# Rescheduling of the pick, one-hot and search slots, and moving the low half of the weights to another engine in the draining passes

A Trainium2 kernel in raw Bass, reviewed for correctness before it was run.

## The reference

~~~python
import numpy as np
import jax
import jax.numpy as jnp
def _softmax(x, axis=-1):
    return jax.nn.softmax(x, axis=axis)
def _gelu(x):
    return jax.nn.gelu(x, approximate=True)
def _silu(x):
    return jax.nn.silu(x)
def _sigmoid(x):
    return jax.nn.sigmoid(x)
def _layernorm(x, axis=-1, eps=1e-05):
    m = jnp.mean(x, axis=axis, keepdims=True)
    v = jnp.var(x, axis=axis, keepdims=True)
    return (x - m) / jnp.sqrt(v + eps)
def _scatter_add(tgt, idx, src, axis=0):
    return tgt.at[idx].add(src)
def _segment_sum(src, seg, n):
    return jax.ops.segment_sum(src, seg, n)
kernel_name = 'mk_xattn_ffn_d1_seqx_r4_dd2202'
def setup_inputs(seed: int=0):
    np.random.seed(seed)
    _w = jnp.asarray
    def _rec_inputs():
        import jax
        import jax.numpy as jnp
        _rk = jax.random.key(seed)
        x = -0.000125 + 0.9999 * jax.random.normal(jax.random.fold_in(_rk, 1), (16, 256, 256), jnp.float32)
        _lenS = 256 - jax.random.randint(jax.random.fold_in(_rk, 7), (16,), 0, max(1, 256 // 4) + 1, jnp.int32)
        _lenS2 = 256 - jax.random.randint(jax.random.fold_in(_rk, 8), (16,), 0, max(1, 256 // 4) + 1, jnp.int32)
        _ctx_1024P = jax.random.normal(jax.random.fold_in(_rk, 11), (16, 16, 256), jnp.float32)
        _ctx_1024c = jax.random.dirichlet(jax.random.fold_in(_rk, 511), 0.3 * jnp.ones((16,), jnp.float32), (16, 256))
        _ctx_1024t = jnp.einsum('bsk,bkd->bsd', _ctx_1024c, _ctx_1024P)
        _ctx_1024t = _ctx_1024t * jax.lax.rsqrt(jnp.mean(jnp.square(_ctx_1024t)) + 1e-12) * 0.953939
        ctx_1024 = -1.52775e-05 + 0.999936 * (_ctx_1024t + 0.3 * jax.random.normal(jax.random.fold_in(_rk, 611), (16, 256, 256), jnp.float32))
        return (x, ctx_1024)
    x, ctx_1024 = _rec_inputs()
    def _L0_xattn_setup():
        import jax, jax.numpy as jnp
        import numpy as np
        D_MODEL = 256
        HEAD_SIZE = 256
        CONTEXT_SIZE = 128
        key = jax.random.key(seed)
        kq, kk, kv, kwq, kwk, kwv = jax.random.split(key, 6)
        B, S = (64, 128)
        scale = 1.0 / np.sqrt(D_MODEL)
        return {'query': jax.random.normal(kq, (B, S, D_MODEL), dtype=jnp.float32), 'key': jax.random.normal(kk, (B, S, D_MODEL), dtype=jnp.float32), 'value': jax.random.normal(kv, (B, S, D_MODEL), dtype=jnp.float32), 'w_q': jax.random.normal(kwq, (D_MODEL, HEAD_SIZE), dtype=jnp.float32) * scale, 'w_k': jax.random.normal(kwk, (D_MODEL, HEAD_SIZE), dtype=jnp.float32) * scale, 'w_v': jax.random.normal(kwv, (D_MODEL, HEAD_SIZE), dtype=jnp.float32) * scale, 'mask': 1}
    _L0_xattn_all = _L0_xattn_setup()
    _L0_xattn_in = {k: v for k, v in _L0_xattn_all.items() if k in ('w_q', 'w_k', 'w_v')}
    del _L0_xattn_all
    def _L0_ffn_setup():
        import jax, jax.numpy as jnp
        import numpy as np
        B, T, D = (2, 256, 256)
        H, DK, K = (8, 128, 8)
        NKEYS = 64
        NEXP = NKEYS * NKEYS
        def _rmsnorm(x, w, eps=1e-06):
            inv = jax.lax.rsqrt(jnp.mean(x * x, axis=-1, keepdims=True) + eps)
            return x * inv * w
        key = jax.random.key(seed)
        ks = jax.random.split(key, 5)
        return {'x': jax.random.normal(ks[0], (B, T, D), jnp.float32), 'w_q': jax.random.normal(ks[1], (H * 2 * DK, D), jnp.float32) * 0.02, 'keys': jax.random.normal(ks[2], (H, NKEYS, 2, DK), jnp.float32) * 0.02, 'expert_down': jax.random.normal(ks[3], (NEXP, D), jnp.float32) * 0.02, 'expert_up': jax.random.normal(ks[4], (NEXP, D), jnp.float32) * 0.02, 'norm_w': jnp.ones((D,), jnp.float32)}
    _L0_ffn_all = _L0_ffn_setup()
    _L0_ffn_in = {k: v for k, v in _L0_ffn_all.items() if k in ('w_q', 'keys', 'expert_down', 'expert_up', 'norm_w')}
    del _L0_ffn_all
    return {'x': x, 'ctx_1024': ctx_1024, 'L0_xattn_w_q': _L0_xattn_in['w_q'], 'L0_xattn_w_k': _L0_xattn_in['w_k'], 'L0_xattn_w_v': _L0_xattn_in['w_v'], 'L0_ffn_w_q': _L0_ffn_in['w_q'], 'L0_ffn_keys': _L0_ffn_in['keys'], 'L0_ffn_expert_down': _L0_ffn_in['expert_down'], 'L0_ffn_expert_up': _L0_ffn_in['expert_up'], 'L0_ffn_norm_w': _L0_ffn_in['norm_w']}
def reference(x, ctx_1024, L0_xattn_w_q, L0_xattn_w_k, L0_xattn_w_v, L0_ffn_w_q, L0_ffn_keys, L0_ffn_expert_down, L0_ffn_expert_up, L0_ffn_norm_w):
    import jax
    import jax.numpy as jnp
    def _L0_xattn_ref(query, key, value, w_q, w_k, w_v, mask):
        import jax, jax.numpy as jnp
        import numpy as np
        D_MODEL = 256
        HEAD_SIZE = 256
        CONTEXT_SIZE = 128
        q = jnp.einsum('bsd,dh->bsh', query, w_q)
        k = jnp.einsum('bsd,dh->bsh', key, w_k)
        v = jnp.einsum('bsd,dh->bsh', value, w_v)
        scale = 1.0 / np.sqrt(query.shape[-1]).astype(np.float32)
        scores = jnp.einsum('bqh,bkh->bqk', q, k) * scale
        if mask:
            S = scores.shape[1]
            causal = jnp.tril(jnp.ones((S, S), dtype=bool))
            scores = jnp.where(causal, scores, -jnp.inf)
        attn = jax.nn.softmax(scores, axis=-1)
        out = jnp.einsum('bqk,bkh->bqh', attn, v)
        return out
    def _L0_ffn_ref(x, w_q, keys, expert_down, expert_up, norm_w):
        import jax, jax.numpy as jnp
        import numpy as np
        B, T, D = (2, 256, 256)
        H, DK, K = (8, 128, 8)
        NKEYS = 64
        NEXP = NKEYS * NKEYS
        def _rmsnorm(x, w, eps=1e-06):
            inv = jax.lax.rsqrt(jnp.mean(x * x, axis=-1, keepdims=True) + eps)
            return x * inv * w
        b, t, d = x.shape
        xn = _rmsnorm(x, norm_w)
        q = (xn @ w_q.T).reshape(b, t, H, 2, DK)
        sim1 = jnp.einsum('bthd,hkd->bthk', q[..., 0, :], keys[:, :, 0, :])
        sim2 = jnp.einsum('bthd,hkd->bthk', q[..., 1, :], keys[:, :, 1, :])
        s1, i1 = jax.lax.top_k(sim1, K)
        s2, i2 = jax.lax.top_k(sim2, K)
        all_idx = (i1[..., :, None] * NKEYS + i2[..., None, :]).reshape(b, t, H, K * K)
        all_sc = (s1[..., :, None] + s2[..., None, :]).reshape(b, t, H, K * K)
        fs, pk = jax.lax.top_k(all_sc, K)
        fi = jnp.take_along_axis(all_idx, pk, axis=-1)
        wd = expert_down[fi]
        wu = expert_up[fi]
        hidden = jax.nn.gelu(jnp.einsum('btd,bthkd->bthk', xn, wd), approximate=False)
        hidden = hidden * jax.nn.relu(fs)
        return jnp.einsum('bthk,bthkd->btd', hidden, wu)
    x = x + _L0_xattn_ref(_layernorm(x, axis=-1), ctx_1024, ctx_1024, L0_xattn_w_q, L0_xattn_w_k, L0_xattn_w_v, 1)
    x = x + _L0_ffn_ref(_layernorm(x, axis=-1), L0_ffn_w_q, L0_ffn_keys, L0_ffn_expert_down, L0_ffn_expert_up, L0_ffn_norm_w)
    return x
_drawn_inputs = setup_inputs
def setup_inputs(seed=0):
    import zlib
    import numpy as np
    out = dict(_drawn_inputs(seed))
    spreads = {'L0_ffn_norm_w': (1.0, 0.6)}
    factors = {'L0_ffn_w_q': 6.796,
     'L0_ffn_keys': 6.724,
     'L0_ffn_expert_down': 6.813,
     'L0_ffn_expert_up': 6.665}
    for name, (base, spread) in spreads.items():
        noise = np.random.default_rng([zlib.crc32(name.encode()), seed]).standard_normal(out[name].shape)
        drawn = base * np.exp(spread * noise) if base else spread * noise
        out[name] = jnp.asarray(drawn.astype(out[name].dtype))
    for name, factor in factors.items():
        out[name] = (out[name] * factor).astype(out[name].dtype)
    return out
~~~

## The kernel before

This version passed the check below.

Parts that the change does not touch are left out, as marked.

~~~python
from contextlib import ExitStack
import concourse.bass as bass
from concourse import mybir
def cross_attention_and_expert_ffn(
    nc: bass.Bass,
    x: bass.AP,
    ctx: bass.AP,
    attn_wq: bass.AP,
    attn_wk: bass.AP,
    attn_wv: bass.AP,
    ffn_wq: bass.AP,
    ffn_keys: bass.AP,
    expert_down: bass.AP,
    expert_up: bass.AP,
    norm_w: bass.AP,
    out: bass.AP,
):
    F32, F16 = mybir.dt.float32, mybir.dt.float16
    U16, I32 = mybir.dt.uint16, mybir.dt.int32
    ALU = mybir.AluOpType
    ACT = mybir.ActivationFunctionType
    X = mybir.AxisListType.X
    P = 128
    NBATCH, NTOK, D = x.shape
    NT = NTOK // P
    ND = D // P
    NHEAD, NKEY, _, DK = ffn_keys.shape
    K = 8
    NPICK = NHEAD * K
    NEXP = NKEY * NKEY
    NE = NEXP // P
    NPAIR = NE // 2
    NSIM = 2 * NHEAD * NKEY
    BANK = 512
    GT = 16
    HG = GT // 2
    NG = P // GT
    SLOTS = NPAIR
    TURN_AT, S_AT = 4, 7
    UP_AT = 5
    HOT_AT = (4, 6, 7, 8, 9, 10, 11, 12)
    FILLS = 12
    NEG = -3.0e38
    assert NT == 2 and ND == 2 and NPICK * 2 == P and NKEY * 2 == P and SLOTS == 2 * NG
    Z_SCALE = 2.0**10
    FULL = 2.0**14
    PICK_SCALE = 2.0**13
    HEADROOM = 2.0**-11
    ONE_OVER = 2130706432.0
    EXPONENT = 0x7F800000
    C_NORM, C_FRONT, C_SEARCH, C_PICK, C_HOT, C_FINAL = 16, 23, 64, 54, 16, 4
    es = ExitStack()
    with es:
        def sb(name, shape, dt=F32):
            return es.enter_context(nc.sbuf_tensor(name, shape, dt))
        def sem(name):
            return es.enter_context(nc.semaphore(name))
        down_t = sb("down_t", [P, 2, ND, NEXP], F16)
        up = sb("up", [P, NE, 2, D], F16)
        keys_q = sb("keys_q", [P, 2, ND, NSIM], F16)
        wqk = sb("wqk", [P, ND, D])
        wv = sb("wv", [P, ND, D])
# ... lines 63 to 112 left out
        gelu = sb("gelu", [P, 2, NTOK])
        w32 = sb("w32", [P, 2, 2, NTOK])
        w_hi = sb("w_hi", [P, 2, 2, NTOK], F16)
        w_lo = sb("w_lo", [P, 2, 2, NTOK], F16)
        down_in, up_in = s_all[:, 0, :, :], s_all[:, 1, :, :]
        spare = up[:, :, :, :].rearrange("p a b c -> p (a b c)").bitcast(F32)
# ... lines 119 to 122 left out
        attn_t = spare[:, 7168:8192].rearrange("p (w a d) -> p w a d", w=2, a=ND)
        norm_row = w32[:, 0, 0, :]
        keys_raw = sims[:]
        setup_room = w_lo[:, 1, :, :].rearrange("p e t -> p (e t)").bitcast(F32)
        norm_col, up_max, all_max = (setup_room[:, 2 * i : 2 * i + 2] for i in range(3))
        key_max, key_scale, key_exp, up_scale, up_exp = (setup_room[:, 6 + i : 7 + i] for i in range(5))
        row_max = w_lo[:, 0, 0, :].bitcast(F32)[:, 0:NE]
        row_scale = w_lo[:, 0, 1, :].bitcast(F32)[:, 0:NE]
        bank = [es.enter_context(nc.psum_tensor(f"bank{i}", [P, BANK], F32)) for i in range(8)]
        acc = bank[0:2]
# ... lines 133 to 191 left out
        w_ready = sem("w_ready")
        w_hi_ready = sem("w_hi_ready")
        w_lo_ready = sem("w_lo_ready")
        up_done = sem("up_done")
        dve_final = sem("dve_final")
        out_ready = sem("out_ready")
        out_stored = sem("out_stored")
        COPIES = ["ctx_t", "normed_t", "q_t", "v", "probs_t", "z_hi", "sim0", "sim1", "sim2", "sim3"]
        NCOPY = len(COPIES)
        def copy_no(b, name):
            return b * NCOPY + COPIES.index(name) + 1
        def after(eng, semaphore, count):
            if isinstance(count, int) and count <= 0:
                return
            eng.wait_ge(semaphore, count)
        def settle(eng):
            eng.sem_inc(settled, 1)
        class Steps:
            def __init__(self, eng, semaphore, start=0):
                self.eng, self.semaphore, self.start, self.n = eng, semaphore, start, 0
            def add(self, instruction):
                instruction.then_inc(self.semaphore, 1)
                self.n += 1
            def met(self):
                self.eng.wait_ge(self.semaphore, self.start + self.n)
            def link(self, instruction):
                self.add(instruction)
                self.met()
        STAGES = dict(front=(0, NBATCH), following=(0, NBATCH - 1), pick=(1, NBATCH + 1), dense=(2, NBATCH + 2),
                      tail=(3, NBATCH + 3))
        def passes(eng, body, extra=lambda it: None):
            def peeled(its):
                for it in its:
                    body(it, {s for s, (a, z) in STAGES.items() if a <= it < z})
                    extra(it)
            peeled(range(0, 3))
            with eng.Fori(3, NBATCH - 1) as it:
                body(it, set(STAGES))
            peeled(range(NBATCH - 1, NBATCH + 3))
        def lagged(stages, k, lag):
            return "dense" in stages if k >= lag else "tail" in stages
        def flat(t):
            return t.rearrange("p a d -> p (a d)")
        block = es.enter_context(nc.Block())
        @block.sync
        def _(sp):
            def weight(dst, src, semaphore):
                sp.dma_start(dst, src).then_inc(semaphore, 16)
            def halves(w):
                return w.rearrange("(a p) n -> p a n", p=P)
            weight(attn_in[:, 0], halves(attn_wq), attn_loaded)
            weight(attn_in[:, 1], halves(attn_wk), attn_loaded)
            sp.dma_start(x_in[:], x[0].rearrange("(t p) d -> p t d", p=P)).then_inc(x_loaded, 16)
            sp.dma_start(ctx_in[:], ctx[0].rearrange("(t p) d -> p t d", p=P)).then_inc(ctx_loaded, 16)
            weight(wv[:], halves(attn_wv), wv_loaded)
            kv = ffn_keys.rearrange("(g h) k s c -> (h k) s g c", h=2)
            for s in range(2):
                weight(keys_in[:, s], kv[:, s], keys_loaded)
            weight(ffn_wq_in, ffn_wq.rearrange("(g p) d -> p g d", p=P), keys_loaded)
            sp.dma_start(norm_col, norm_w.rearrange("(a p) -> p a", p=P),
                         allow_slow_non_contiguous=True).then_inc(keys_loaded, 16)
            weight(norm_row, norm_w.partition_broadcast(P), down_loaded)
            for w, src, semaphore in ((down_in, expert_down, down_loaded), (up_in, expert_up, up_loaded)):
# ... lines 255 to 257 left out
            def load_x(b):
                after(sp, x1_ready, b)
                sp.dma_start(x_in[:], x[b].rearrange("(t p) d -> p t d", p=P)).then_inc(x_loaded, 16)
            def load_ctx(b):
                after(sp, front_filled, (b - 1) * FILLS + 4 if not isinstance(b, int) or b > 0 else 0)
                sp.dma_start(ctx_in[:], ctx[b].rearrange("(t p) d -> p t d", p=P)).then_inc(ctx_loaded, 16)
            def body(it, stages):
                if "tail" in stages:
# ... lines 266 to 268 left out
                    ).then_inc(out_stored, 16)
                if "front" in stages and not (isinstance(it, int) and it == NBATCH - 1):
                    load_ctx(it + 1)
                    load_x(it + 1)
            for it in range(0, 3):
                body(it, {"front"})
            with sp.Fori(3, NBATCH - 1) as it:
                body(it, {"front", "tail"})
            for it in range(NBATCH - 1, NBATCH + 3):
                body(it, {"tail"})
            sp.wait_ge(out_stored, 16 * NBATCH)
        @block.gpsimd
        def _(pool):
            st = Steps(pool, setup_pool)
            st.add(nc.gpsimd.memset(ident[:], 0.0))
            st.add(nc.gpsimd.memset(ident16[:], 0.0))
            st.add(nc.gpsimd.memset(causal[:], 0.0))
            st.add(nc.gpsimd.memset(hot_b[:].rearrange("p a b c t -> p (a b c t)"), 0.0))
            st.add(nc.gpsimd.iota(col[:], [[1, P], [0, GT]], base=0, channel_multiplier=0,
                                  allow_small_or_imprecise_dtypes=True))
            st.met()
            for m in (ident, ident16):
                st.add(nc.gpsimd.affine_select(out=m[:], in_=m[:], compare_op=ALU.not_equal, fill=1.0, base=0,
                                               pattern=[[-1, P]], channel_multiplier=1))
            for c in (0, 2 * P):
                st.add(nc.gpsimd.affine_select(out=causal[:, c : c + P], in_=causal[:, c : c + P],
                                               compare_op=ALU.is_ge, fill=NEG, base=0,
                                               pattern=[[-1, P]], channel_multiplier=1))
            st.met()
            nc.gpsimd.memset(newton[:], 0.0).then_inc(consts, 1)
            rmax = bass.bass_isa.ReduceOp.max
            pool.wait_ge(key_max_ready, 1)
            nc.gpsimd.partition_all_reduce(key_scale, key_max, P, rmax).then_inc(key_max_shared, 1)
            pool.wait_ge(down_loaded, 16 * 3)
            nc.gpsimd.tensor_tensor(down_in, down_in, norm_row.unsqueeze(1).to_broadcast([P, NE, D]),
                                    ALU.mult).then_inc(down_normed, 1)
            pool.wait_ge(experts_max_ready, 1)
            nc.gpsimd.partition_all_reduce(all_max, up_max, P, rmax).then_inc(experts_max_shared, 1)
            pool.wait_ge(scales_ready, 1)
            nc.gpsimd.tensor_tensor(up_in, up_in, up_scale.unsqueeze(1).to_broadcast([P, NE, D]),
                                    ALU.mult).then_inc(up_scaled, 1)
            for i in range(NG):
                tiles = slice(i * NE // NG, (i + 1) * NE // NG)
                pool.wait_ge(up_hi_ready, i + 1)
                nc.gpsimd.tensor_tensor(up[:, tiles, 1, :], up_in[:, tiles], up[:, tiles, 0, :],
                                        ALU.subtract).then_inc(up_lo_ready, 1)
            def body(it, stages):
                for k in range(SLOTS):
                    n = (it - 2) * NPAIR + k
                    if "dense" in stages:
                        if k == 0:
                            pool.wait_ge(s_stored, (it - 1) * NG)
                        pool.wait_ge(gelu_ready, n + 1)
                        after(pool, w_lo_ready, n - 1)
                        after(pool, w_hi_ready, n - 1)
                        nc.gpsimd.tensor_tensor(w32[:, k % 2], gelu[:], s_all[:, it % 2, 2 * k : 2 * k + 2, :],
                                                ALU.mult).then_inc(w_ready, 1)
                    if lagged(stages, k, 1):
                        pool.wait_ge(w_hi_ready, n)
                        after(pool, up_done, n - 2)
                        nc.gpsimd.tensor_tensor(w_lo[:, (k - 1) % 2], w32[:, (k - 1) % 2], w_hi[:, (k - 1) % 2],
                                                ALU.subtract).then_inc(w_lo_ready, 1)
            passes(pool, body)
        @block.scalar
        def _(act):
            act.wait_ge(attn_turned, 1)
            for w in range(2):
                nc.scalar.activation(flat(attn_t[:, w]), bank[w][:], ACT.Copy).then_inc(attn_t_ready, 1)
            act.wait_ge(wqk_made, 1)
            nc.scalar.activation(flat(wqk[:]), bank[2][:], ACT.Copy, scale=float(D) ** -0.5).then_inc(wqk_ready, 1)
            act.wait_ge(keys_turned, 1)
            for s in range(2):
                nc.scalar.activation(keys_t[:, s], bank[4 + s][:], ACT.Copy).then_inc(keys_t_ready, 1)
            def copy(dst, src, **kw):
                nc.scalar.activation(dst, src, ACT.Copy, **kw).then_inc(copied, 1)
            def body(it, stages):
                for k in range(SLOTS):
                    n = (it - 2) * NPAIR + k
                    if "dense" in stages:
                        act.wait_ge(h_filled, n + 1)
                        after(act, w_ready, n)
                        for e in range(2):
                            g = nc.scalar.activation(gelu[:, e, :], h_ps[k % 2][:, e * NTOK : (e + 1) * NTOK],
                                                     ACT.Gelu, scale=gelu_scale[:, 2 * k + e : 2 * k + e + 1])
                        g.then_inc(gelu_ready, 1)
                    if lagged(stages, k, 1):
                        act.wait_ge(w_ready, n)
                        after(act, up_done, n - 2)
                        nc.scalar.activation(w_hi[:, (k - 1) % 2], w32[:, (k - 1) % 2], ACT.Copy).then_inc(w_hi_ready, 1)
                    if "pick" in stages:
                        b = it - 1
                        if S_AT <= k < S_AT + NG:
                            g = k - S_AT
                            if g == 0:
                                after(act, w_ready, (b - 1) * NPAIR)
                            act.wait_ge(s_filled, b * NG + g + 1)
                            tiles = s_all[:, (it + 1) % 2].rearrange("p j (t n) -> p t j n", t=NT)
                            for half in range(2):
                                at = g * GT + half * HG
                                s = nc.scalar.activation(
                                    tiles[:, :, :, at : at + HG],
                                    s_ps[half][:].rearrange("p (t j n) -> p t j n", t=NT, n=HG), ACT.Copy,
                                    scale=s_scale[:, 0:1])
                            s.then_inc(s_stored, 1)
                    if "front" in stages:
                        b = it
                        def filled(i):
                            act.wait_ge(front_filled, b * FILLS + i + 1)
                        if k == 0:
                            filled(0)
                            copy(flat(ctx_t[:]), f_ps[0][:])
                            filled(1)
                            copy(flat(normed_t[:]), f_ps[1][:])
                        if k == 1:
# ... lines 383 to 394 left out
                        if k == 7:
                            filled(7)
                            after(act, h_filled, (it - 2) * NPAIR)
                            copy(flat(z16[:, it % 3, 0]), f_ps[1][:])
                        if 8 <= k < 12:
                            i = k - 8
                            filled(8 + i)
                            after(act, sims_used, (b - 1) * NT + i // 2 + 1 if not isinstance(b, int) or b > 0 else 0)
                            copy(sims[:, i // 2, (i % 2) * BANK : (i % 2 + 1) * BANK], f_ps[i % 2][:])
                    if isinstance(it, int) and it == 1 and UP_AT <= k < UP_AT + NG:
                        i = k - UP_AT
                        tiles = slice(i * NE // NG, (i + 1) * NE // NG)
                        act.wait_ge(up_scaled, 1)
                        nc.scalar.activation(up[:, tiles, 0, :], up_in[:, tiles], ACT.Copy).then_inc(up_hi_ready, 1)
                    if "pick" in stages:
                        b = it - 1
                        if k == TURN_AT:
                            act.wait_ge(picks_turned, b + 1)
                            after(act, hot_ready, b * NG * NT)
                            nc.scalar.activation(picks_t[:].rearrange("p q t -> p (q t)"),
                                                 s_ps[0][:].bitcast(F16)[:, 0 : 4 * P], ACT.Copy).then_inc(picks_t_ready, 1)
            def experts(it):
                if it != 0:
                    return
                act.wait_ge(row_scale_ready, 1)
                for q in range(NE // 4 + 1):
# ... lines 421 to 432 left out
        def _(dve):
            st = Steps(dve, setup_dve)
            def ts(o, i, s1, s2, op0, op1=None):
                return nc.vector.tensor_scalar(o, i, s1, s2, op0, op1) if op1 is not None else nc.vector.tensor_scalar(
                    o, i, s1, s2, op0)
            def power_of_two(o, i, steps):
# ... lines 439 to 441 left out
            def keys():
# ... lines 443 to 449 left out
                nc.vector.tensor_reduce(key_max, flat(keys_raw), X, ALU.max,
                                        apply_absolute_value=True).then_inc(key_max_ready, 1)
                dve.wait_ge(key_max_shared, 1)
                st.link(ts(key_scale, key_scale, 1e-30, None, ALU.max))
# ... lines 454 to 456 left out
                st.link(nc.vector.tensor_copy(keys_q[:, 0], keys_raw))
                nc.vector.tensor_tensor(keys_q[:, 1], keys_raw, keys_q[:, 0], ALU.subtract).then_inc(keys_q_ready, 1)
            def down_scales():
                dve.wait_ge(down_normed, 1)
                st.link(nc.vector.tensor_reduce(row_max, down_in, X, ALU.max, apply_absolute_value=True))
                st.add(nc.vector.tensor_reduce(up_max[:, 0:1], row_max, X, ALU.max))
                st.link(ts(row_max, row_max, 1e-30, None, ALU.max))
# ... lines 464 to 472 left out
            def experts(it):
# ... lines 474 to 486 left out
                for g in range(NE * ND // 4):
# ... lines 488 to 490 left out
                    nc.vector.tensor_tensor(down_t[:, 1, a, cols], bank[g % 4][:], down_t[:, 0, a, cols],
                                            ALU.subtract).then_inc(down_lo_ready, 1)
            def normalise(src, steps, factor, eps, scale, ready):
                for t in range(NT):
# ... lines 495 to 512 left out
            def layernorm_x(b):
# ... lines 514 to 517 left out
                assert steps.n == C_NORM, steps.n
            def search(t, at, b):
                steps = Steps(dve, dve_search, b * C_SEARCH + (2 * t + at) * 2 * NHEAD)
                if not at:
                    dve.wait_ge(copied, copy_no(b, "sim1" if t == 0 else "sim3"))
                    if t == 0:
                        after(dve, picks_ready, b)
                else:
                    steps.met()
                settle(dve)
                for s in range(2):
                    for h in range(NHEAD):
                        c = (s * NHEAD + h) * NKEY
                        if at:
                            steps.add(nc.vector.max_index(top_at[:, s, t, h, :], top[:, s, t, h, :], sims[:, t, c : c + NKEY]))
                        else:
                            steps.add(nc.vector.max(top[:, s, t, h, :], sims[:, t, c : c + NKEY]))
                if at:
                    steps.met()
                    dve.sem_inc(sims_used, 1)
            def best_sums(b, pick):
                after(dve, s_filled, b * NG)
                pairs = [P, NT * NHEAD, K, K]
                side = lambda s: top[:, s].rearrange("p t h k -> p (t h) k")
# ... lines 542 to 566 left out
            def encode(b, it, pick):
# ... lines 568 to 586 left out
                pick.met()
                after(dve, picks_turned, b)
                def code(q):
                    return picks[:, q].rearrange("p t k -> p (t k)")
                pick.add(nc.vector.scalar_tensor_tensor(code(0), key2_low, float(NKEY), key_of[:, 0], ALU.mult, ALU.add))
                pick.add(nc.vector.tensor_copy(code(1), key2_high))
                pick.link(nc.vector.tensor_copy(code(2), weight))
                pick.link(nc.vector.tensor_tensor(code(3), weight, code(2), ALU.subtract))
                dve.sem_inc(picks_ready, 1)
            def one_hot(g, b, hot):
                if g == 0:
                    dve.wait_ge(picks_t_ready, b + 1)
                after(dve, s_filled, b * NG + g - 1)
                cols = slice(g * GT, (g + 1) * GT)
                hot.add(nc.vector.tensor_tensor(
                    hot_a[:, g % 2], picks_t[:, 0, cols].unsqueeze(1).to_broadcast([P, P, GT]), col[:], ALU.is_equal))
                after(dve, hot_ready, (b * NG + g) * NT)
                hot.add(nc.vector.tensor_tensor(
                    hot_j[:], picks_t[:, 1, cols].unsqueeze(1).to_broadcast([P, NE, GT]), col[:, 0:NE, :], ALU.is_equal))
                hot.met()
                for t in range(NT):
                    rows = slice(t * NPICK, (t + 1) * NPICK)
                    nc.vector.tensor_tensor(
                        hot_b[rows, g % 2, :, t * NE : (t + 1) * NE, :],
                        hot_j[rows].unsqueeze(1).to_broadcast([NPICK, 2, NE, GT]),
                        picks_t[rows, 2:4, cols].unsqueeze(2).to_broadcast([NPICK, 2, NE, GT]),
                        ALU.mult).then_inc(hot_ready, 1)
            def body(it, stages):
                front = Steps(dve, dve_front, it * C_FRONT)
                pick = Steps(dve, dve_pick, (it - 1) * C_PICK)
                hot = Steps(dve, dve_hot, (it - 1) * C_HOT)
                fin = Steps(dve, dve_final, (it - 3) * C_FINAL)
                for k in range(SLOTS):
                    if "pick" in stages:
                        b = it - 1
                        if k == 0:
                            best_sums(b, pick)
                        if k == 1:
                            find_ranks(pick)
                    if "tail" in stages and k == 2:
                        dve.wait_ge(up_done, (it - 2) * NPAIR)
                        for half in range(2):
                            for t in range(NT):
                                o = x1[:, it % 3, t, :]
                                fin.add(nc.vector.scalar_tensor_tensor(
                                    o, acc[t][:, half * D : (half + 1) * D], token_scale[:, it % 3, t : t + 1], o,
                                    ALU.mult, ALU.add))
                            fin.met()
                        dve.sem_inc(out_ready, 1)
                    if "pick" in stages and k == 2:
                        mark_ranks(pick)
                    if "front" in stages:
                        b = it
                        if k == 2:
                            dve.wait_ge(front_filled, b * FILLS + 4)
                            after(dve, front_filled, (b - 1) * FILLS + 6 if not isinstance(b, int) or b > 0 else 0)
                            front.link(nc.vector.tensor_tensor(probs, f_ps[0][:, 0 : 3 * P], causal[:], ALU.add))
                            front.add(nc.vector.tensor_reduce(neg_max[:, 0:1], probs[:, 0:P], X, ALU.max, negate=True))
                            front.link(nc.vector.tensor_reduce(neg_max[:, 1:2], probs[:, P : 3 * P], X, ALU.max,
                                                               negate=True))
                            dve.sem_inc(scores_masked, 1)
                    if "pick" in stages and k == 2:
                        encode(it - 1, it, pick)
                    if "pick" in stages and k == HOT_AT[0]:
                        one_hot(0, it - 1, hot)
                    if "front" in stages:
                        b = it
                        if k == 5:
                            dve.wait_ge(probs_ready, 2 * (b + 1))
                            front.link(nc.vector.reciprocal(inv_sum[:], row_sum[:]))
                            dve.wait_ge(front_filled, b * FILLS + 7)
                            after(dve, out_stored, (it - 2) * 16)
                            for t in range(NT):
                                front.add(nc.vector.scalar_tensor_tensor(
                                    x1[:, it % 3, t, :], f_ps[1][:, t * D : (t + 1) * D], inv_sum[:, t : t + 1],
                                    x_in[:, t, :], ALU.mult, ALU.add))
                            front.met()
                            dve.sem_inc(x1_ready, 1)
                            normalise(lambda t: x1[:, it % 3, t, :], front, 1.0 + 1e-6, 1e-11, Z_SCALE, z_ready)
                        if k == 7:
                            dve.wait_ge(copied, copy_no(b, "z_hi"))
                            after(dve, h_filled, (it - 2) * NPAIR)
                            nc.vector.tensor_tensor(flat(z16[:, it % 3, 1]), f_ps[1][:], flat(z16[:, it % 3, 0]),
                                                    ALU.subtract).then_inc(z_lo_ready, 1)
                        if isinstance(it, int) and it == 0 and k == 8:
                            down_scales()
                        if isinstance(it, int) and it == 0 and k == 12:
                            up_largest()
                        if k in (10, 11):
                            search(0, k == 11, b)
                        if k in (13, 14):
                            search(1, k == 14, b)
                    if "pick" in stages and k in HOT_AT[1:]:
                        one_hot(HOT_AT.index(k), it - 1, hot)
                    if "following" in stages and k == 12:
                        layernorm_x(it + 1)
                for name, steps, count, stage in (("front", front, C_FRONT, "front"), ("pick", pick, C_PICK, "pick"),
                                                  ("hot", hot, C_HOT, "pick"), ("final", fin, C_FINAL, "tail")):
                    assert steps.n == (count if stage in stages else 0), (name, steps.n)
            dve.wait_ge(consts, 1)
            layernorm_x(0)
            keys()
            passes(dve, body, experts)
        @block.tensor
        def _(pe):
            mm, turn = nc.tensor.matmul, nc.tensor.transpose
            pe.wait_ge(attn_loaded, 16 * 2)
            pe.wait_ge(consts, 1)
            for w in range(2):
                for a in range(ND):
                    for c in range(ND):
                        t = turn(bank[w][:, c * D + a * P : c * D + (a + 1) * P], attn_in[:, w, a, c * P : (c + 1) * P],
                                 ident[:])
# ... lines 700 to 713 left out
            for a in range(ND):
                for s in range(2):
                    for h in range(NHEAD):
                        t = mm(bank[2 * a + s][:, h * NKEY : (h + 1) * NKEY],
                               ffn_wq_in[:, 2 * h + s, a * P : (a + 1) * P], keys_t[:, s, h * NKEY : (h + 1) * NKEY],
                               start=True, stop=True)
            t.then_inc(keys_made, 1)
            pe.wait_ge(wv_loaded, 16)
            def experts(it):
                if it == 1:
                    pe.wait_ge(up_lo_ready, NG)
                if it != 0:
                    return
                pe.wait_ge(keys_raw_ready, 1)
                for g in range(NE * ND // 4):
                    a, q = g % ND, g // ND
                    pe.wait_ge(down_scaled, 4 * (q + 1))
                    after(pe, down_lo_ready, g - 3)
                    for i in range(4):
                        t = turn(bank[g % 4][:, i * P : (i + 1) * P], down_in[:, 4 * q + i, a * P : (a + 1) * P], ident[:])
                    t.then_inc(down_turned, 1)
                pe.wait_ge(down_lo_ready, NE * ND // 4)
            def body(it, stages):
                for k in range(SLOTS):
                    n = (it - 2) * NPAIR + k
                    if "dense" in stages:
                        if k == 0:
                            pe.wait_ge(z_lo_ready, it - 1)
                        after(pe, gelu_ready, n - 1)
                        for e in range(2):
                            j = 2 * k + e
                            terms = [(gp, zp, a) for gp, a in ((0, 0), (0, 1), (1, 0), (1, 1)) for zp in range(2 - gp)]
                            for i, (gp, zp, a) in enumerate(terms):
                                h = mm(h_ps[k % 2][:, e * NTOK : (e + 1) * NTOK], down_t[:, gp, a, j * P : (j + 1) * P],
                                       z16[:, (it + 1) % 3, zp, a, :], start=(i == 0), stop=(i == len(terms) - 1))
                        h.then_inc(h_filled, 1)
                    if "pick" in stages:
                        b = it - 1
                        if S_AT <= k < S_AT + NG:
                            g = k - S_AT
                            pe.wait_ge(hot_ready, (b * NG + g + 1) * NT)
                            if g == 0:
                                pe.wait_ge(picks_t_ready, b + 1)
                            else:
                                pe.wait_ge(s_stored, b * NG + g)
                            for i in range(GT):
                                o = s_ps[i // HG][:].rearrange("p (j t) -> p j t", t=HG)
                                for part in range(2):
                                    m = mm(o[:, :, i % HG], hot_a[:, g % 2, :, i], hot_b[:, g % 2, part, :, i],
                                           start=(part == 0), stop=(part == 1))
                            m.then_inc(s_filled, 1)
                    if "front" in stages:
                        front(it, k)
                    if lagged(stages, k, 2):
                        j = (k - 2) % NPAIR
                        pe.wait_ge(w_hi_ready, n - 1)
                        pe.wait_ge(w_lo_ready, n - 1)
                        if j == 0:
                            after(pe, out_ready, it - 2)
                        for t in range(NT):
                            for e in range(2):
                                cols = slice(t * P, (t + 1) * P)
                                mm(acc[t][:, 0 : 2 * D], w_hi[:, j % 2, e, cols],
                                   up[:, 2 * j + e].rearrange("p q d -> p (q d)"),
                                   start=(j == 0 and e == 0), stop=False)
                                u = mm(acc[t][:, 0:D], w_lo[:, j % 2, e, cols], up[:, 2 * j + e, 0, :],
                                       start=False, stop=(j == NPAIR - 1 and e == 1))
                        u.then_inc(up_done, 1)
                    if "front" in stages and k == 7:
                        pe.wait_ge(z_ready, NT * (it + 1))
                        turn_tiles(f_ps[1], normed)
                    if "pick" in stages:
                        b = it - 1
                        if k == TURN_AT:
                            pe.wait_ge(picks_ready, b + 1)
                            after(pe, s_stored, b * NG)
                            turned = s_ps[0][:].bitcast(F16)
                            for q in range(4):
# ... lines 792 to 802 left out
            def front(b, k):
                def from_(name):
                    pe.wait_ge(copied, copy_no(b, name))
                if k == 0:
                    pe.wait_ge(ctx_loaded, 16 * (b + 1))
                    after(pe, copied, copy_no(b - 1, "sim2") if not isinstance(b, int) or b > 0 else 0)
                    turn_tiles(f_ps[0], ctx_in)
                    pe.wait_ge(normed_ready, NT * (b + 1))
                    after(pe, copied, copy_no(b - 1, "sim3") if not isinstance(b, int) or b > 0 else 0)
                    turn_tiles(f_ps[1], normed)
                if k == 1:
# ... lines 814 to 844 left out
                if 8 <= k < 12:
                    i = k - 8
                    t, c = i // 2, i % 2
                    if i == 0:
                        if isinstance(b, int) and b == 0:
                            pe.wait_ge(keys_q_ready, 1)
                        from_("z_hi")
# ... lines 852 to 860 left out
_INS = ["x", "ctx_1024", "L0_xattn_w_q", "L0_xattn_w_k", "L0_xattn_w_v", "L0_ffn_w_q", "L0_ffn_keys",
        "L0_ffn_expert_down", "L0_ffn_expert_up", "L0_ffn_norm_w"]
def kernel(**inputs):
# ... lines 864 to 868 left out
    for name in _INS:
        a = np.ascontiguousarray(inputs[name])
        arrays[f"in_{name}"] = a
        args.append(nc.dram_tensor(f"in_{name}", a.shape, mybir.dt.from_np(a.dtype), kind="ExternalInput").ap())
    shape = arrays["in_x"].shape
    args.append(nc.dram_tensor("out_dram", shape, mybir.dt.float32, kind="ExternalOutput").ap())
# ... lines 875 to 877 left out
~~~

## The change

The change rebalances the sixteen slots of each pass. One-hot building and the score matmuls start a slot later for most groups, and the second top-k search moves to slots 14 and 15. In pass 1, where the expert tables are still being converted, all searches move to the end so that they do not hold up the one-hots. In the last two passes the Vector engine has little left to do, so it takes over the `w_lo` subtraction from GpSimd through a shared helper `low_part`, which shortens the drain.

~~~diff
--- before.py
+++ after.py
@@ -35,11 +35,12 @@
     GT = 16
     HG = GT // 2
     NG = P // GT
     SLOTS = NPAIR
-    TURN_AT, S_AT = 4, 7
+    TURN_AT = 4
+    S_AT = (7, 9, 10, 11, 12, 13, 14, 15)
     UP_AT = 5
-    HOT_AT = (4, 6, 7, 8, 9, 10, 11, 12)
+    HOT_AT = (4, 7, 8, 9, 10, 11, 12, 13)
     FILLS = 12
     NEG = -3.0e38
     assert NT == 2 and ND == 2 and NPICK * 2 == P and NKEY * 2 == P and SLOTS == 2 * NG
     Z_SCALE = 2.0**10
@@ -227,8 +228,16 @@
             peeled(range(0, 3))
             with eng.Fori(3, NBATCH - 1) as it:
                 body(it, set(STAGES))
             peeled(range(NBATCH - 1, NBATCH + 3))
+        def low_part(engine, eng, it, k):
+            n = (it - 2) * NPAIR + k
+            eng.wait_ge(w_hi_ready, n)
+            after(eng, up_done, n - 2)
+            engine.tensor_tensor(w_lo[:, (k - 1) % 2], w32[:, (k - 1) % 2], w_hi[:, (k - 1) % 2],
+                                 ALU.subtract).then_inc(w_lo_ready, 1)
+        def front_over(it):
+            return isinstance(it, int) and it > NBATCH
         def lagged(stages, k, lag):
             return "dense" in stages if k >= lag else "tail" in stages
         def flat(t):
             return t.rearrange("p a d -> p (a d)")
@@ -322,13 +331,10 @@
                         after(pool, w_lo_ready, n - 1)
                         after(pool, w_hi_ready, n - 1)
                         nc.gpsimd.tensor_tensor(w32[:, k % 2], gelu[:], s_all[:, it % 2, 2 * k : 2 * k + 2, :],
                                                 ALU.mult).then_inc(w_ready, 1)
-                    if lagged(stages, k, 1):
-                        pool.wait_ge(w_hi_ready, n)
-                        after(pool, up_done, n - 2)
-                        nc.gpsimd.tensor_tensor(w_lo[:, (k - 1) % 2], w32[:, (k - 1) % 2], w_hi[:, (k - 1) % 2],
-                                                ALU.subtract).then_inc(w_lo_ready, 1)
+                    if lagged(stages, k, 1) and not front_over(it):
+                        low_part(nc.gpsimd, pool, it, k)
             passes(pool, body)
         @block.scalar
         def _(act):
             act.wait_ge(attn_turned, 1)
@@ -356,10 +362,10 @@
                         after(act, up_done, n - 2)
                         nc.scalar.activation(w_hi[:, (k - 1) % 2], w32[:, (k - 1) % 2], ACT.Copy).then_inc(w_hi_ready, 1)
                     if "pick" in stages:
                         b = it - 1
-                        if S_AT <= k < S_AT + NG:
-                            g = k - S_AT
+                        if k in S_AT:
+                            g = S_AT.index(k)
                             if g == 0:
                                 after(act, w_ready, (b - 1) * NPAIR)
                             act.wait_ge(s_filled, b * NG + g + 1)
                             tiles = s_all[:, (it + 1) % 2].rearrange("p j (t n) -> p t j n", t=NT)
@@ -616,8 +622,10 @@
                 pick = Steps(dve, dve_pick, (it - 1) * C_PICK)
                 hot = Steps(dve, dve_hot, (it - 1) * C_HOT)
                 fin = Steps(dve, dve_final, (it - 3) * C_FINAL)
                 for k in range(SLOTS):
+                    if lagged(stages, k, 1) and front_over(it):
+                        low_part(nc.vector, dve, it, k)
                     if "pick" in stages:
                         b = it - 1
                         if k == 0:
                             best_sums(b, pick)
@@ -671,12 +679,16 @@
                         if isinstance(it, int) and it == 0 and k == 8:
                             down_scales()
                         if isinstance(it, int) and it == 0 and k == 12:
                             up_largest()
-                        if k in (10, 11):
-                            search(0, k == 11, b)
-                        if k in (13, 14):
-                            search(1, k == 14, b)
+                        first = 14 if isinstance(it, int) and it == 1 else 10
+                        if k in (first, first + 1):
+                            search(0, k == first + 1, b)
+                        if first == 14 and k == 15:
+                            search(1, False, b)
+                            search(1, True, b)
+                        if first == 10 and k in (14, 15):
+                            search(1, k == 15, b)
                     if "pick" in stages and k in HOT_AT[1:]:
                         one_hot(HOT_AT.index(k), it - 1, hot)
                     if "following" in stages and k == 12:
                         layernorm_x(it + 1)
@@ -748,10 +760,10 @@
                                        z16[:, (it + 1) % 3, zp, a, :], start=(i == 0), stop=(i == len(terms) - 1))
                         h.then_inc(h_filled, 1)
                     if "pick" in stages:
                         b = it - 1
-                        if S_AT <= k < S_AT + NG:
-                            g = k - S_AT
+                        if k in S_AT:
+                            g = S_AT.index(k)
                             pe.wait_ge(hot_ready, (b * NG + g + 1) * NT)
                             if g == 0:
                                 pe.wait_ge(picks_t_ready, b + 1)
                             else:
~~~

## The check

The check is the build for the chip, then a run in the instruction-level simulator with its race detector on. The run must end, and the outputs must be finite and agree with the reference within bounds. The ways it can end:

A. it passes
B. a data race: two accesses to the same memory (SBUF, PSUM or DRAM) that nothing orders, a PSUM bank conflict among them
C. a semaphore race: a wait that different increments can meet, or an increment or clear that is not ordered with a wait and can change what the wait sees
D. deadlock or hang: instructions wait on each other for ever, whether the build finds the cycle, the simulator stops, or the run times out
E. NaN or inf turns up in an output or on the way
F. wrong values: finite, but they differ from the reference by more than the check allows
G. a read of memory that was never written or still holds another tile's data, or an access out of bounds
H. the build refuses the kernel: no space, an operand or instruction that the hardware rules do not allow, or a check of the builder such as low-precision accumulation
I. the chip stops the program with an error

## The review, before the run

Sizes: NE = 32, NPAIR = SLOTS = 16, NG = 8, NBATCH = 16. Passes 0–2 and 15–18 are peeled, and 3–14 run in `Fori`. `front_over(it)` is true only for passes 17 and 18.

**One-hots and score groups.** `one_hot(g)` runs at slots 4, 7, 8, …, 13 and PE's group g at 7, 9, …, 15.
- `hot_a` and `hot_b` have two buffers. `after(dve, s_filled, b * NG + g - 1)` makes group g wait for group g-2. For g=3, DVE slot 9 waits for PE slot 9, which needs `hot_ready` from DVE slot 7 and `s_stored` from ACT slot 7. There is no cycle.
- PE slot 8 may need `z_lo`, which DVE issues in slot 7 before `one_hot(1)`.
- Group 7 now ends at slot 15. The next pass's `best_sums`, the pick transposes and Pool's `s_stored` wait all follow by semaphore.
- PE and ACT both use `S_AT.index(k)`, so they agree.

**Search.** The order t0/max, t0/index, t1/max, t1/index holds in both variants, so `b * C_SEARCH + (2 * t + at) * 2 * NHEAD` stays right. Each pass adds 64 increments to `dve_search` and 2 to `sims_used`. ACT's next overwrite of `sims` waits for `sims_used`. Of other engines' work, the late search in pass 1 waits only on copies that ACT makes at slots 9 and 11. Safe.

**Operands of `low_part` on DVE.** Shapes and dtypes are those of the Pool form, and the kernel already does a mixed F32/F16 subtract on DVE. `w32` is covered transitively: `w_hi_ready >= n` follows ACT's `w_ready >= n`. The `w_lo` buffer is free after `up_done >= n-2`. The total is still 256 increments.

**Deadlock in the drain.** At pass 17 slot 2, DVE needs `w_hi_ready` 242 and `up_done` 240. Both are reachable before PE's `after(pe, out_ready, it - 2)`. DVE then raises `out_ready` and pair 240 proceeds. Safe.

**Handover of `w_lo_ready`.** This place deserves the least trust. The semaphore had one producer, so its count named the pair. It now has two.
- Pool's last call is pass 16, k=15: n = 14·16+15 = 239, pair 238, the 239th increment. It waits for `w_hi_ready` 239 and `up_done` 237.
- DVE's first call is pass 17, k=0: n = 240, pair 239, meant as the 240th. It waits for `w_hi_ready` 240 and `up_done` 238.

What could order Pool's 239th before DVE's first?
- `up_done` 238 means PE finished pair 237, which waited only for `w_lo_ready` 238.
- `w_hi_ready` 240 comes from ACT after `w_ready` 240. That is Pool's `w32` product for pair 239, which Pool issues **before** the subtraction for pair 238 in the same slot.
- ACT's gelu for pair 240 needs `h_filled` 241, and PE reaches that after requiring only `w_lo_ready` 238.
- DVE's own earlier work in pass 16 waits on nothing later in this chain.

So the two increments are unordered. PE at pass 17, k=0 does `pe.wait_ge(w_lo_ready, n - 1)`, which is 239. Either 239 Pool increments or 238 Pool increments plus DVE's can meet it. In the second case PE reads `w_lo[:, 0]` for pair 238 while Pool may still be writing it. Pool's own wait `after(pool, w_lo_ready, n - 1)` at 239 is equally ambiguous. The Trainium skill's "Trainium Architecture — The Big Picture" says that engines run in parallel and synchronise only through semaphores, so nothing else orders them.

By rough timing Pool wins: after `w_ready` 240, ACT must run two gelus and the `w_hi` copy before DVE starts. Values are then probably right and nothing hangs. The race detector, however, judges order and not luck. A separate semaphore for DVE, or a DVE wait for `w_lo_ready >= n - 1` before its first call, would close the gap.

**Numerics.** The arithmetic is the same subtraction; nothing else changes.

Chances: A 18%, B 11%, C 63%, D 3%, E 1%, F 1%, G 1%, H 1%, I 1%.

Forecast: C

## The result

The version failed with a semaphore race.

~~~text
SemaphoreRace: DVE (I-3785) increments semaphore 158:w_lo_ready from 239 to 240 and is not ordered after PE (I-7381)'s wait for it >= 239, which can be met by Pool (I-763) (incremented it to 239) and also by this update: on hardware the wait may pass after either.
~~~

## The repair

A later version passed the same check. Against the failing version:

~~~diff
--- before.py
+++ after.py
@@ -187,18 +187,19 @@
         s_filled = sem("s_filled")
         s_stored = sem("s_stored")
         dve_pick = sem("dve_pick")
         dve_hot = sem("dve_hot")
         h_filled = sem("h_filled")
         gelu_ready = sem("gelu_ready")
         w_ready = sem("w_ready")
         w_hi_ready = sem("w_hi_ready")
         w_lo_ready = sem("w_lo_ready")
+        w_lo_late = sem("w_lo_late")
         up_done = sem("up_done")
         dve_final = sem("dve_final")
         out_ready = sem("out_ready")
         out_stored = sem("out_stored")
         COPIES = ["ctx_t", "normed_t", "q_t", "v", "probs_t", "z_hi", "sim0", "sim1", "sim2", "sim3"]
         NCOPY = len(COPIES)
         def copy_no(b, name):
             return b * NCOPY + COPIES.index(name) + 1
         def after(eng, semaphore, count):
@@ -223,24 +224,31 @@
         def passes(eng, body, extra=lambda it: None):
             def peeled(its):
                 for it in its:
                     body(it, {s for s, (a, z) in STAGES.items() if a <= it < z})
                     extra(it)
             peeled(range(0, 3))
             with eng.Fori(3, NBATCH - 1) as it:
                 body(it, set(STAGES))
             peeled(range(NBATCH - 1, NBATCH + 3))
+        LATE = (NBATCH - 1) * NPAIR - 1
         def low_part(engine, eng, it, k):
             n = (it - 2) * NPAIR + k
             eng.wait_ge(w_hi_ready, n)
             after(eng, up_done, n - 2)
             engine.tensor_tensor(w_lo[:, (k - 1) % 2], w32[:, (k - 1) % 2], w_hi[:, (k - 1) % 2],
-                                 ALU.subtract).then_inc(w_lo_ready, 1)
+                                 ALU.subtract).then_inc(w_lo_late if front_over(it) else w_lo_ready, 1)
+        def after_low_part(eng, it, k):
+            n = (it - 2) * NPAIR + k
+            if isinstance(it, int) and n - 2 >= LATE:
+                eng.wait_ge(w_lo_late, n - 1 - LATE)
+            else:
+                after(eng, w_lo_ready, n - 1)
         def front_over(it):
             return isinstance(it, int) and it > NBATCH
         def lagged(stages, k, lag):
             return "dense" in stages if k >= lag else "tail" in stages
         def flat(t):
             return t.rearrange("p a d -> p (a d)")
         block = es.enter_context(nc.Block())
         @block.sync
         def _(sp):
@@ -322,19 +330,19 @@
                 nc.gpsimd.tensor_tensor(up[:, tiles, 1, :], up_in[:, tiles], up[:, tiles, 0, :],
                                         ALU.subtract).then_inc(up_lo_ready, 1)
             def body(it, stages):
                 for k in range(SLOTS):
                     n = (it - 2) * NPAIR + k
                     if "dense" in stages:
                         if k == 0:
                             pool.wait_ge(s_stored, (it - 1) * NG)
                         pool.wait_ge(gelu_ready, n + 1)
-                        after(pool, w_lo_ready, n - 1)
+                        after_low_part(pool, it, k)
                         after(pool, w_hi_ready, n - 1)
                         nc.gpsimd.tensor_tensor(w32[:, k % 2], gelu[:], s_all[:, it % 2, 2 * k : 2 * k + 2, :],
                                                 ALU.mult).then_inc(w_ready, 1)
                     if lagged(stages, k, 1) and not front_over(it):
                         low_part(nc.gpsimd, pool, it, k)
             passes(pool, body)
         @block.scalar
         def _(act):
             act.wait_ge(attn_turned, 1)
@@ -773,19 +781,19 @@
                                 for part in range(2):
                                     m = mm(o[:, :, i % HG], hot_a[:, g % 2, :, i], hot_b[:, g % 2, part, :, i],
                                            start=(part == 0), stop=(part == 1))
                             m.then_inc(s_filled, 1)
                     if "front" in stages:
                         front(it, k)
                     if lagged(stages, k, 2):
                         j = (k - 2) % NPAIR
                         pe.wait_ge(w_hi_ready, n - 1)
-                        pe.wait_ge(w_lo_ready, n - 1)
+                        after_low_part(pe, it, k)
                         if j == 0:
                             after(pe, out_ready, it - 2)
                         for t in range(NT):
                             for e in range(2):
                                 cols = slice(t * P, (t + 1) * P)
                                 mm(acc[t][:, 0 : 2 * D], w_hi[:, j % 2, e, cols],
                                    up[:, 2 * j + e].rearrange("p q d -> p (q d)"),
                                    start=(j == 0 and e == 0), stop=False)
                                 u = mm(acc[t][:, 0:D], w_lo[:, j % 2, e, cols], up[:, 2 * j + e, 0, :],
~~~

## Which parts matter

Each of these was run through the same check:

- only the part of the repair at lines 196 to 196 (from `up_done = sem("up_done")`) of the failing version: failed with a semaphore race, as before
- only the part of the repair at lines 232 to 232 (from `def low_part(engine, eng, it, k):`) of the failing version: failed with a semaphore race, as before
- the repair without its part at lines 331 to 331 (from `after(pool, w_lo_ready, n - 1)`) of the failing version: deadlocked ("DeadlockException: Deadlock detected! / simulate(): machine quiescent with 42 timeline(s) still parked — deadlock: /   core 0 I-122: parked on SemWait { wait: SyncWait { sync_type: semaphore, id: 162, ant_name: Some("out_ready"), wait_mode: sem_ge_imm, wait_value: Some(15), wait_reg: None }, receive_overhead_ns: 0 }")
- the repair without its part at lines 782 to 782 (from `pe.wait_ge(w_lo_ready, n - 1)`) of the failing version: deadlocked ("DeadlockException: Deadlock detected! / simulate(): machine quiescent with 40 timeline(s) still parked — deadlock: /   core 0 I-122: parked on SemWait { wait: SyncWait { sync_type: semaphore, id: 162, ant_name: Some("out_ready"), wait_mode: sem_ge_imm, wait_value: Some(15), wait_reg: None }, receive_overhead_ns: 0 }")

## Why

**The fault.** Before the change, every `w_lo_ready` increment came from Pool, so each count named one pair. The change puts the subtraction in `low_part`, which always ends in `.then_inc(w_lo_ready, 1)`. Pool calls it while `not front_over(it)`, and DVE calls it afterwards. With NBATCH = 16, `front_over` holds in passes 17 and 18.

With `n = (it - 2) * NPAIR + k` and NPAIR = 16:
- Pool's last call is pass 16, k = 15, n = 239. It is the 239th increment, for pair 238, in `w_lo[:, 0]`.
- DVE's first call is pass 17, k = 0, n = 240. It is meant as the 240th increment, for pair 239, in `w_lo[:, 1]`.
- PE at pass 17, k = 0 executes `pe.wait_ge(w_lo_ready, n - 1)`, which is 239, and then reads `w_lo[:, 0]`.

DVE's call waits for `w_hi_ready` 240 and `up_done` 238.
- `up_done` 238 comes from PE's step at n = 239, which required only `w_lo_ready` 238.
- `w_hi_ready` 240 follows `w_ready` 240. Pool issues that product before the subtraction for pair 238 in the same slot.

Neither wait covers Pool's 239th increment, and neither puts DVE behind PE's wait for 239. The value 239 can therefore mean Pool's 239 increments, or 238 of them plus DVE's first. That matches the message: DVE raises the semaphore from 239 to 240 and "is not ordered after PE (I-7381)'s wait for it >= 239".

**The repair.** DVE's increments go to `w_lo_late`, so each semaphore has one producer working in order. `LATE` is 15·16 − 1 = 239.
- At n = 240, `after_low_part` still waits for `w_lo_ready` 239, which only Pool can now supply.
- From n = 241 it waits for `w_lo_late` n − 240, starting at 1.
- DVE makes 16 calls in pass 17 and one in pass 18, which is 17. PE's last wait, at n = 257, asks for 17.

This cures the fault, because the count again names one pair.

**What the runs of parts decide.** The declaration alone, or the part at line 232 alone, left the race as it was. Both waits must move together with the increments, because `w_lo_ready` now stops at 239.
- With PE's old wait kept, PE at pass 17, k = 1 asks for 240 and stops. `up_done` stays at 239. DVE's later wait at slot 2 needs 240, so the fifteenth `out_ready` never comes.
- With Pool's old wait kept, Pool at pass 17, k = 1 stops before `w_ready` 242. ACT then never gives `w_hi_ready` 242. DVE's `low_part` at slot 2 stops on that, ahead of the tail work that raises `out_ready`.

Both chains agree with the parked wait for `out_ready` 15. The message does not name that waiter's engine.

`S_AT`, `HOT_AT` and the `search` slots have no part in the fault. The repair leaves them as they are and passes.

**Not settled.** The tool printed only PE's wait. By the code, Pool's own wait for 239 at n = 240 is ambiguous in the same way, but no run shows it reported. Keeping one semaphore and making DVE wait for `w_lo_ready` 239 before its first call was not run.

## On a chip

By the code it could do harm: if DVE's increment landed before Pool's 239th, PE could multiply with `w_lo[:, 0]` only partly written for pair 238, giving a slightly wrong result without any error. The Trainium skill's "Trainium Architecture — The Big Picture" says the engines run in parallel and synchronise only through semaphores, so nothing else holds PE back. DVE must first wait for ACT's later copy, so Pool may usually win, but no run measured that margin.

## The review in hindsight

The forecast was right, and it named the wait that the tool reported. The deciding step was to number the increments across the handover: Pool's last is the 239th, and DVE's first is meant as the 240th. The review then checked what DVE's two waits imply. "`up_done` 238 means PE finished pair 237, which waited only for `w_lo_ready` 238" and the remark that Pool issues the pair 239 product before the pair 238 subtraction removed the two possible orderings.

The first remedy it offered, a separate semaphore for DVE, is the one the repair uses. It did not say that the waits on Pool and PE must move with the increments. The runs of parts show that leaving either one behind deadlocks. Its other remedy, a DVE wait for `w_lo_ready >= n - 1`, was stated as closing the gap but was not run.

The view that Pool wins by rough timing was given without figures. The forecast did not rest on it.

## What to carry to other kernels

When work that increments a counting semaphore moves from one engine to another partway through a kernel, number the last increment of the old producer and the first of the new one. Then look for a wait that orders the two; if none does, the count at the handover no longer says which piece of work finished. A second semaphore for the new producer is what the repair used here; with one, check that every consumer's wait is split at the same count. Here, leaving one wait on the old semaphore turned the race into a deadlock.
